# A change to a kernel

A Trainium2 kernel in raw Bass. Each change is traced through the code before it is run; then its result is given, and at the end why.

## The inputs

From the reference program:

~~~python
kernel_name = 'mk_vit_tower_d1_tok_img256_r4_a5154c'
~~~

The reference program's inputs, by name, type and shape:

~~~text
x: float32 [16, 1, 224, 224]
L0_tok_pe_w: float32 [64, 1, 4, 4]
L0_tok_pe_b: float32 [64]
L0_tok_pe_ng: float32 [64]
L0_tok_pe_nb: float32 [64]
L0_tok_n1g: float32 [2, 64]
L0_tok_n1b: float32 [2, 64]
L0_tok_qkv_w: float32 [2, 192, 64]
L0_tok_qkv_b: float32 [2, 192]
L0_tok_rpb: float32 [2, 169, 8]
L0_tok_proj_w: float32 [2, 64, 64]
L0_tok_proj_b: float32 [2, 64]
L0_tok_n2g: float32 [2, 64]
L0_tok_n2b: float32 [2, 64]
L0_tok_w1: float32 [2, 256, 64]
L0_tok_b1: float32 [2, 256]
L0_tok_w2: float32 [2, 64, 256]
L0_tok_b2: float32 [2, 64]
L0_attn_W_fused: float32 [195, 64]
L0_attn_W0: float32 [64, 256]
L0_attn_W1: float32 [256, 64]
L0_attn_P0: float32 [64, 256]
L0_attn_P1: float32 [256, 64]
L0_ffn_gate_w: float32 [64, 8]
L0_ffn_gate_b: float32 [8]
L0_ffn_w1: float32 [8, 64, 256]
L0_ffn_b1: float32 [8, 256]
L0_ffn_w2: float32 [8, 256, 64]
L0_ffn_b2: float32 [8, 64]
~~~

## The kernel

This version passes the check below. Parts that the changes do not touch are left out, as marked.

~~~python
from contextlib import ExitStack
import concourse.bass as bass
from concourse import mybir
F32 = mybir.dt.float32
I32 = mybir.dt.int32
ALU = mybir.AluOpType
ACT = mybir.ActivationFunctionType
AX = mybir.AxisListType
B = 16
C = 64
WS = 7
NW = 8
N = WS * WS
SIDE = NW * WS
NH = 8
HD = C // NH
SHIFT = WS // 2
KEEP = WS - SHIFT
PAIRS = NW // 2
HALF = 64
P = 128
# ... lines 22 to 28 stand in the diff
T = SIDE * SIDE
L = P // B
J = 7
CH = J * L
CHUNKS = T // CH
QKV3 = 3 * C + 3
QUAD = 4
# ... lines 36 to 42 left out
RT = 8
ROUTES = TOKENS // (RT * P)
TILES = ROUTES * RT
PER = 4
# ... lines 47 to 53 left out
class Steps:
    def __init__(self, sem, per):
        self.sem, self.per, self.base, self.n = sem, per, 0, 0
    def start(self, group, done=0):
        self.base, self.n = group * self.per, done
# ... lines 59 to 61 left out
    def wait(self, engine):
        engine.wait_ge(self.sem, self.base + self.n)
# ... lines 64 to 67 left out
        self.half, self.odd, self.g = half, odd, half * 2 + odd
# ... lines 69 to 74 left out
def after(engine, sem, value):
    if not isinstance(value, int) or value > 0:
        engine.wait_ge(sem, value)
# ... lines 78 to 83 left out
def swin_block(nc, k, V, src, dst, moves_of):
    with ExitStack() as ctx:
        def sb(name, shape, dt=F32):
            return ctx.enter_context(nc.sbuf_tensor(f"{name}_{k}", shape, dt))
        def sem(name):
            return nc.alloc_semaphore(f"{name}_{k}")
        banks = [ctx.enter_context(nc.psum_tensor(f"bank{i}_{k}", [P, 512], F32)) for i in range(8)]
        ps_a, ps_pt1, ps_c, ps_d, ps_s0, ps_s1, ps_pt0, ps_o = banks
        ps_s, ps_pt = [ps_s0, ps_s1], [ps_pt0, ps_pt1]
        w_qkv = sb("w_qkv", [P, 3 * C])
        w_proj = sb("w_proj", [P, C])
# ... lines 95 to 101 left out
        ident = sb("ident", [P, P])
        neghalf = sb("neghalf", [P, PAIRS])
        head_mask = sb("head_mask", [C, NH])
        masks = sb("masks", [HALF + N, 3, N])
# ... lines 106 to 108 left out
        patches = sb("patches", [PIX + 1, 2, NW, HALF]) if k == 0 else None
        xa = sb("xa", [P, 2, PAIRS, C])
        xr = sb("xr", [P, 2, PAIRS, C])
        xt = sb("xt", [P, 512])
        kt = sb("kt", [C, 512])
        q_rows = sb("q_rows", [P, 2, NW, HALF])
        k_rows = sb("k_rows", [P, 2, NW, NH, N])
        low_k_rows = sb("low_k_rows", [P, 2, NW, NH, N]) if k else None
        v_blk = sb("v_blk", [P, 2, NW, NH // 2, 2 * HV])
# ... lines 118 to 125 stand in the diff
        xt2 = sb("xt2", [P, 512])
        hid = sb("hid", [P, 2, 512])
        xo = sb("xo", [P, 2, PAIRS, C])
        norms = {}
        for name in ("pe", "ln1", "ln2"):
            norms[name] = dict(
                xc=sb(f"{name}_xc", [P, PAIRS, C]), sq=sb(f"{name}_sq", [P, PAIRS, C]),
                xn=sb(f"{name}_xn", [P, PAIRS, C]), s=sb(f"{name}_s", [P, PAIRS]),
                m=sb(f"{name}_m", [P, PAIRS]), ss=sb(f"{name}_ss", [P, PAIRS]),
                var=sb(f"{name}_var", [P, PAIRS]), rstd=sb(f"{name}_rstd", [P, PAIRS]),
                chain=Steps(sem(f"{name}_chain"), 9 if name == "pe" else 7), rstd_ready=sem(f"{name}_rstd"))
        loaded, zeroed = sem("loaded"), sem("zeroed")
        prep = sem("prep")
        prep_pe = sem("prep_pe")
        prep_act = sem("prep_act")
        row_moved = sem("row_moved")
        x_in = [sem("x_in0"), sem("x_in1")]
        xp_psum = sem("xp_psum")
        xr_ready, xt_psum, xt_ready = sem("xr_ready"), sem("xt_psum"), sem("xt_ready")
        qk_psum, qk_ready, v_psum = sem("qk_psum"), sem("qk_ready"), sem("v_psum")
# ... lines 146 to 152 stand in the diff
        stored = [sem("stored0"), sem("stored1")]
        bias_set = sem("bias_set")
        pe_fold = sem("pe_fold")
        def fill_bias():
            first = k_rows[HALF:HALF + N, 0, 0, :, :]
            for u in range(2):
                for w in range(NW):
                    for low, rows in enumerate((k_rows, low_k_rows)[:k + 1]):
                        kind = 2 * low + (w == NW - 1)
                        out = rows[HALF:HALF + N, u, w, :, :]
                        if k and kind:
                            m = masks[HALF:HALF + N, kind - 1, :].unsqueeze(1).broadcast_to([N, NH, N])
                            nc.vector.tensor_tensor(out, first, m, ALU.add)
# ... lines 166 to 180 stand in the diff
                load(bias_in[:, 0:3 * C], V["qkv_b"][k:k + 1, :])
                load(bias_in[:, 3 * C:], V["b1"][k:k + 1, :])
                with nc.allow_non_contiguous_dma(reason="a column of 64"):
                    load(norm_g[:, 0:1], V["n1g"][k:k + 1, :].rearrange("a c -> c a"))
                    load(norm_g[:, 1:2], V["n2g"][k:k + 1, :].rearrange("a c -> c a"))
                    load(norm_b[:, 0:1], V["n1b"][k:k + 1, :].rearrange("a c -> c a"))
                    load(norm_b[:, 1:2], V["n2b"][k:k + 1, :].rearrange("a c -> c a"))
                if k == 0:
                    load(w_pe[0:PIX, :], V["pe_t"][:, :])
                    load(w_pe[PIX:PIX + 1, :], V["pe_b"].rearrange("(a c) -> a c", a=1))
                    load(pe_gain[:, :], V["pe_ng"].rearrange("(a c) -> a c", a=1).broadcast_to([P, C]))
                    sp.dma_start(pe_shift[:, :], V["pe_nb"].rearrange("(a c) -> a c", a=1).broadcast_to([P, C])).then_inc(loaded, 16)
                sp.wait_ge(prep_act, 1)
                for rq in range(WS):
                    for h in range(NH):
                        base = V["rpb_t"][k, h, :]
                        row0 = HALF + rq * WS
                        src_ap = bass.AP(tensor=base.tensor, offset=base.offset + 13 * rq,
# ... lines 199 to 201 left out
                if k == 1:
                    sp.dma_start(masks[HALF:HALF + N, :, :], V["masks"].rearrange("m q k -> q m k")).then_inc(bias_set, 16)
                sp.wait_ge(prep, 8)
                sp.dma_start(ones_row(w_qkv), folded[:, 0:3 * C]).then_inc(row_moved, 16)
                sp.dma_start(ones_row(w_up), folded[:, 3 * C:]).then_inc(row_moved, 16)
            @block.gpsimd
            def _(pool):
                nc.gpsimd.memset(ident[:, :], 0.0).then_inc(prep_pe, 1)
# ... lines 210 to 221 stand in the diff
                nc.gpsimd.affine_select(out=q2, in_=q2, compare_op=ALU.not_equal, fill=1.0, base=-(N - 1),
                                        pattern=[[0, 2 * NW], [1, HALF]], channel_multiplier=1).then_inc(prep_pe, 1)
            @block.vector
            def _(dve):
                for t in (w_qkv, w_proj, w_up):
                    nc.vector.memset(t[:, :], 0.0).then_inc(zeroed, 1)
                nc.vector.memset(k_rows[:, :, :, :, :], 0.0).then_inc(prep_act, 1)
                if k:
                    nc.vector.memset(low_k_rows[:, :, :, :, :], 0.0).then_inc(prep_act, 1)
                    dve.wait_ge(prep_act, 2)
                nc.vector.memset(v_blk[0:HALF, :, :, :, :], 0.0).then_inc(prep, 1)
# ... lines 233 to 239 stand in the diff
                    dve.wait_ge(prep, 3)
                    nc.vector.memset(patches[:, :, :, :], 1.0).then_inc(prep, 1)
                    dve.wait_ge(prep, 4)
# ... lines 243 to 253 stand in the diff
                nc.vector.tensor_scalar(w_qkv[0:C, :], w_qkv[0:C, :], norm_g[:, 0:1], None, ALU.mult).then_inc(prep, 1)
                nc.vector.tensor_scalar(w_up[0:C, :], w_up[0:C, :], norm_g[:, 1:2], None, ALU.mult).then_inc(prep, 1)
                dve.wait_ge(prep, 8)
                dve.wait_ge(row_moved, 32)
                nc.vector.tensor_scalar(w_qkv[:, 0:C], w_qkv[:, 0:C], float(HD) ** -0.5, None, ALU.mult)
                dve.wait_ge(bias_set, 16 * (WS * NH + (k == 1)))
# ... lines 260 to 266 stand in the diff
            T = norms[name]
            c = T["chain"]
            c.start(group.g)
            c.did(nc.vector.tensor_reduce(T["s"][:, :], x, AX.X, ALU.add))
# ... lines 271 to 273 left out
            c.did(nc.vector.tensor_tensor(T["xc"][:, :, :], x, T["m"][:, :].unsqueeze(2).broadcast_to([P, PAIRS, C]), ALU.subtract))
# ... lines 275 to 280 left out
        def norm_apply(eng, name, group, affine=False):
# ... lines 282 to 286 left out
            c.did(nc.vector.tensor_tensor(out, T["xc"][:, :, :], T["rstd"][:, :].unsqueeze(2).broadcast_to([P, PAIRS, C]), ALU.mult))
            if affine:
                c.wait(eng)
                c.did(nc.vector.tensor_tensor(out, out, pe_gain[:, :].unsqueeze(1).broadcast_to([P, PAIRS, C]), ALU.mult))
# ... lines 291 to 293 left out
                c.did(nc.vector.tensor_tensor(xa[:, group.odd, :, :], out, pe_shift[:, :].unsqueeze(1).broadcast_to([P, PAIRS, C]), ALU.add))
# ... lines 295 to 307 left out
        def sync_load(sp, group):
# ... lines 309 to 313 left out
            else:
# ... lines 315 to 317 left out
                for half in range(2):
                    sp.dma_start(xa[HALF * half:HALF * half + N, u, :, :],
                                 tokens(src[bass.ds(g, 1)].rearrange("g w t c -> (g w) t c"), half)).then_inc(x_in[u], 16)
        def sync_store(sp, group):
            g, u = group.g, group.odd
            sp.wait_ge(out_ready, g + 1)
            for half in range(2):
                sp.dma_start(tokens(dst[bass.ds(g, 1)].rearrange("g w t c -> (g w) t c"), half),
                             xo[HALF * half:HALF * half + N, u, :, :]).then_inc(stored[u], 16)
        def pe_patch(pe, group):
# ... lines 328 to 330 left out
            if isinstance(g, int) and g == 1:
                pe.wait_ge(norms["pe"]["chain"].sem, 3)
            for p in range(PAIRS):
# ... lines 334 to 336 left out
        def pe_transpose(pe, out, x):
            settle(pe)
            for p in range(PAIRS):
                i = nc.tensor.transpose(out[0:C, p * P:(p + 1) * P], x[:, p, :], ident[:, :])
            return i
        def pe_xt(pe, group):
# ... lines 343 to 345 left out
            if k == 0 and not (isinstance(g, int) and g + 1 >= GROUPS):
                pe.wait_ge(norms["pe"]["chain"].sem, (g + 1) * PE_N + 3)
            pe_transpose(pe, ps_a, norms["ln1"]["xn"]).then_inc(xt_psum, 1)
        def pe_qk(pe, group):
            pe.wait_ge(xt_ready, group.g + 1)
            nc.tensor.matmul(ps_a[:, :], w_qkv[:, 0:2 * C], xt[:, :], start=True, stop=True).then_inc(qk_psum, 1)
        def pe_v(pe, group):
            pe.wait_ge(qk_ready, group.g * 2 + 2)
            for p in range(PAIRS):
                i = nc.tensor.matmul(ps_a[:, p * C:(p + 1) * C], xt[:, p * P:(p + 1) * P], w_qkv[:, 2 * C:3 * C],
                                     start=True, stop=True)
            i.then_inc(v_psum, 1)
        def pe_scores(pe, group, p):
# ... lines 359 to 364 left out
            for half in range(2):
                w = 2 * p + half
                i = nc.tensor.matmul(ps_s[p % 2][HALF * half:HALF * half + HALF, 0:KEYS],
                                     q_rows[:, u, w, :],
                                     rows_of(group)[:, u, w, :, :].rearrange("p h n -> p (h n)"),
                                     start=True, stop=True)
            i.then_inc(s_psum, 1)
        def pe_probs_t(pe, group, p):
            g = group.g
            pe.wait_ge(exp_ready, g * 4 + (p + 1))
            after(pe, pt_ready, g * 4 + (p - 1))
            for hp in range(NH // 2):
                i = nc.tensor.transpose(ps_pt[p % 2][:, hp * P:(hp + 1) * P],
                                        probs[:, p % 2, 2 * hp:2 * hp + 2, :].rearrange("p a b -> p (a b)"), ident[:, :])
            i.then_inc(p_psum, 1)
        def pe_pv(pe, group, p):
            g, u = group.g, group.odd
# ... lines 382 to 400 stand in the diff
            for p in range(PAIRS):
                i = nc.tensor.matmul(ps_d[:, p * C:(p + 1) * C], ot[:, p * P:(p + 1) * P], w_proj[:, :],
                                     start=True, stop=True)
            i.then_inc(proj_psum, 1)
        def pe_xt2(pe, group):
            pe.wait_ge(norms["ln2"]["chain"].sem, group.g * LN_N + LN_N)
            pe_transpose(pe, ps_d, norms["ln2"]["xn"]).then_inc(t2_psum, 1)
        def pe_up(pe, group):
            pe.wait_ge(xt2_ready, group.g + 1)
            after(pe, out_ready, group.g)
            for f, bank in enumerate((ps_c, ps_d)):
                nc.tensor.matmul(bank[:, :], w_up[:, f * P:(f + 1) * P], xt2[:, :], start=True, stop=True).then_inc(h_psum, 1)
        def pe_down(pe, group):
            pe.wait_ge(h_ready, group.g * 2 + 2)
            for p in range(PAIRS):
# ... lines 416 to 420 left out
        def act_xt(act, group):
# ... lines 422 to 424 left out
            nc.scalar.copy(xt[0:C, :], ps_a[0:C, :]).then_inc(xt_ready, 1)
        def act_qk(act, group):
# ... lines 427 to 429 left out
            nc.scalar.copy(q_rows[0:C, u, :, :].rearrange("p w q -> p (w q)"), ps_a[0:C, :]).then_inc(qk_ready, 1)
            after(act, k_ready, g * 2)
            nc.scalar.copy(kt[:, :], ps_a[C:2 * C, :]).then_inc(qk_ready, 1)
        def act_exp(act, group, p):
            act.wait_ge(shifted, group.g * 4 + (p + 1))
            nc.scalar.activation(probs[:, p % 2, :, 0:N], probs[:, p % 2, :, 0:N], ACT.Exp).then_inc(exp_ready, 1)
        def act_pt(act, group, p):
            g = group.g
# ... lines 438 to 448 stand in the diff
            after(act, h_psum, g * 2)
            nc.scalar.copy(xt2[0:C, :], ps_d[0:C, :]).then_inc(xt2_ready, 1)
        def act_gelu(act, group):
            g = group.g
            after(act, y_psum, g)
            for f, bank in enumerate((ps_c, ps_d)):
                act.wait_ge(h_psum, g * 2 + (f + 1))
                nc.scalar.activation(hid[:, f, :], bank[:, :], ACT.Gelu).then_inc(h_ready, 1)
        def dve_pe_stats(dve, group):
            dve.wait_ge(xp_psum, group.g + 1)
            norm_stats(dve, "pe", group, ps_a[:, 0:PAIRS * C].rearrange("p (a c) -> p a c", a=PAIRS))
# ... lines 460 to 465 left out
        def dve_shift(dve, group, p):
            g = group.g
            dve.wait_ge(s_psum, g * 4 + (p + 1))
            s = ps_s[p % 2][:, 0:KEYS].rearrange("p (h n) -> p h n", h=NH)
# ... lines 470 to 472 left out
            nc.vector.tensor_tensor(probs[:, p % 2, :, 0:N], s, row_max[:, p % 2, :].unsqueeze(2).broadcast_to([P, NH, N]),
                                    ALU.subtract).then_inc(shifted, 1)
        def dve_v(dve, group):
            g, u = group.g, group.odd
            dve.wait_ge(v_psum, g + 1)
            after(dve, pv_done, g * 4 - 4)
            v = ps_a[:, 0:PAIRS * C].rearrange("p (a h d) -> p a h d", a=PAIRS, d=HD)
            blk = v_blk[:, u, :, :, :].rearrange("p (a w) h d -> p w a h d", w=2)
            for half in range(2):
                rows = v[HALF * half:HALF * half + HALF]
# ... lines 483 to 497 stand in the diff
            dve.wait_ge(xr_ready, g + 1)
            after(dve, x1b_ready, g - 1)
            nc.vector.tensor_tensor(x1[:, u, :, :], xr[:, u, :, :], ps_d[:, 0:PAIRS * C].rearrange("p (a c) -> p a c", a=PAIRS),
                                    ALU.add).then_inc(x1_ready, 1)
# ... lines 502 to 506 left out
        def dve_out(dve, group):
# ... lines 508 to 511 left out
            nc.vector.tensor_tensor(xo[:, u, :, :], x1b[:, u, :, :], ps_c[:, 0:PAIRS * C].rearrange("p (a c) -> p a c", a=PAIRS),
# ... lines 513 to 518 left out
        def pool_x1b(pool, group):
# ... lines 520 to 523 left out
            nc.gpsimd.tensor_tensor(x1b[:, u, :, :], x1[:, u, :, :],
                                    b_down[:, :].unsqueeze(1).broadcast_to([P, PAIRS, C]), ALU.add).then_inc(x1b_ready, 1)
        def pool_keys(pool, group, part):
# ... lines 527 to 533 left out
            for h in range(NH):
# ... lines 535 to 537 left out
        def steps(eng, step):
            def one(group, low):
                def do(piece, by, *rest):
                    other = group.on(by)
                    if isinstance(other.g, int):
                        if not 0 <= other.g < GROUPS:
                            return
                        other.low = other.g >= UNCUT
                    else:
                        other.low = low
                    piece(eng, other, *rest)
                step(do)
            def run(first, last, low=False):
                with eng.Fori(first // 2, last // 2) as i:
                    one(Group(i, 0), low)
                    one(Group(i, 1), low)
            def peel(first, last):
                for g in range(first, last):
                    one(Group(g // 2, g % 2), None)
            start = 2 * BACK
            if k == 0:
                stop = GROUPS - AHEAD - 1
                peel(-AHEAD, start)
                run(start, stop)
                peel(stop, GROUPS + BACK)
            else:
                stop, again, stop2 = UNCUT - AHEAD - 1, UNCUT, GROUPS - AHEAD - 1
# ... lines 565 to 568 left out
                peel(stop2, GROUPS + BACK)
        with nc.Block() as block:
            @block.sync
            def _(sp):
                def at(group):
                    for piece, by in ((sync_load, 3), (sync_store, -2)):
                        other = group.on(by)
                        if not isinstance(other.g, int) or 0 <= other.g < GROUPS:
# ... lines 577 to 589 left out
                def images(i):
                    for j in range(size):
                        at(Group(i * (size // 2) + j // 2, j % 2))
                        for m in range(span):
                            part = j - m * per - LATE
                            if 0 <= part < PARTS:
                                b, ends = i * span + (m - 1), m * per
                                if not isinstance(b, int) or b >= 0:
# ... lines 598 to 606 left out
                for g in range(passes * size, GROUPS + BACK):
                    at(Group(g // 2, g % 2))
                    if g == min(passes * size + LATE, GROUPS + BACK - 1):
                        move(B - 1, passes * size // 2, 0, 0, 1)
                for u in range(2):
                    sp.wait_ge(stored[u], GROUPS // 2 * 32)
                sp.wait_ge(moved, B * len(moves_of(0)) * 16)
            @block.tensor
            def _(pe):
# ... lines 616 to 628 stand in the diff
                    do(pe_probs_t, 0, 3)
                    if k == 0:
                        do(pe_patch, 3)
                    do(pe_pv, 0, 2)
                    do(pe_scores, 1, 1)
                    do(pe_down, -2)
                    do(pe_probs_t, 1, 0)
                    do(pe_pv, 0, 3)
                    do(pe_xt2, -1)
                    do(pe_xt, 2)
                steps(pe, step)
# ... lines 640 to 651 stand in the diff
                    do(act_pt, 1, 0)
                    do(act_xt2, -1)
                    do(act_exp, 1, 1)
                    do(act_xt, 2)
                steps(act, step)
            @block.vector
# ... lines 658 to 668 stand in the diff
                    do(dve_ln1_apply, 2)
                    do(dve_shift, 1, 1)
                    do(dve_ln2_apply, -1)
                    if k == 0:
                        do(dve_pe_stats, 3)
# ... lines 674 to 689 left out
def fast_weights(nc, V, x):
    with ExitStack() as ctx:
        def sb(name, shape, dt=F32):
            return ctx.enter_context(nc.sbuf_tensor("f_" + name, shape, dt))
        def sem(name):
            return ctx.enter_context(nc.semaphore("f_" + name))
        banks = [ctx.enter_context(nc.psum_tensor(f"f_bank{i}", [P, 512], F32)) for i in range(8)]
# ... lines 697 to 700 left out
        ident = sb("ident", [P, P])
# ... lines 702 to 758 left out
        loaded, prep, flag_ready = sem("loaded"), sem("prep"), sem("flag_ready")
# ... lines 760 to 798 left out
        with nc.Block() as block:
            @block.sync
            def _(sp):
                sp.dma_start(w_f[:, :], V["w_fused_t"]).then_inc(loaded, 16)
                for j, names in enumerate((("W0_t", "P0_t"), ("W1", "P1"))):
                    for part, name in enumerate(names):
                        sp.dma_start(w_in[:, j, part, :, :], V[name].rearrange("(h p) c -> p h c", p=P)).then_inc(loaded, 16)
            @block.gpsimd
            def _(pool):
                nc.gpsimd.memset(ident[:, :], 0.0).then_inc(prep, 1)
# ... lines 809 to 813 left out
                nc.gpsimd.affine_select(out=ident[:, :], in_=ident[:, :], compare_op=ALU.not_equal, fill=1.0,
                                        base=0, pattern=[[-1, P]], channel_multiplier=1).then_inc(prep, 1)
                nc.gpsimd.affine_select(out=fold_m[:, :], in_=fold_m[:, :], compare_op=ALU.not_equal, fill=1.0,
                                        base=-C, pattern=[[-1, C]], channel_multiplier=1).then_inc(prep, 1)
                blocks = by_image(same_image[:, :])
                nc.gpsimd.affine_select(out=blocks, in_=blocks, compare_op=ALU.is_ge, fill=0.0, base=0,
                                        pattern=[[-L, B], [0, L]], channel_multiplier=1).then_inc(prep, 1)
                pool.wait_ge(prep, 8)
                nc.gpsimd.affine_select(out=blocks, in_=blocks, compare_op=ALU.is_ge, fill=0.0, base=L - 1,
                                        pattern=[[L, B], [0, L]], channel_multiplier=-1).then_inc(prep, 1)
            @block.vector
            def _(dve):
# ... lines 826 to 842 left out
                nc.vector.tensor_reduce(row_of[:, :], ident[:, :].rearrange("p (j r t) -> p r j t", r=QUAD, t=L), AX.XY, ALU.add)
                nc.vector.tensor_reduce(token_of[:, :], ident[:, :].rearrange("p (b t) -> p t b", t=L), AX.X, ALU.add)
                nc.vector.tensor_tensor(fold_s[:, :], ident[:, 0:C], fold_m[:, :], ALU.add)
                dve.wait_ge(loaded, 16 * 5)
# ... lines 847 to 849 left out
                nc.vector.tensor_copy(s1[:, :, :, 0:C], s_in[:, 1, :, :].unsqueeze(2).broadcast_to([P, 2, B, C]))
                dve.wait_ge(wt_psum, 4)
                nc.vector.tensor_copy(s0_t[0:C, :, :], ps_ht[0:C, 0:F].unsqueeze(1).broadcast_to([C, B, F]))
                nc.vector.tensor_copy(s1_t[0:C, :, :], ps_hr[0:C, 0:F].unsqueeze(1).broadcast_to([C, B, F]))
            @block.tensor
            def _(pe):
                pe.wait_ge(wsum_ready, 2)
                for j, bank in enumerate((ps_ht, ps_hr)):
                    for half in range(2):
                        nc.tensor.transpose(bank[0:C, half * P:half * P + P], s_in[:, j, half, :], ident[:, :]).then_inc(wt_psum, 1)
# ... lines 860 to 888 left out
        with nc.Block() as block:
# ... lines 890 to 904 left out
            def _(pe):
# ... lines 906 to 908 left out
                def main(out, pad, state, order, more=False):
                    for r, j, b in order:
                        last = mm(out[4 * L * j:4 * L * j + 4 * L], window(pad, b), state[:, b, :],
                                  start=(r == 0), stop=(r == QUAD - 1 and not more))
                    return last
                def setup(g):
                    need(pe, now_ready, g * 3 + 3)
                    nc.tensor.transpose(ps_dp[0:C, 0:P], now[:, C:2 * C], ident[:, :])
                    nc.tensor.transpose(ps_dp[0:C, P:2 * P], now[:, 0:C], ident[:, :]).then_inc(kq_psum, 1)
# ... lines 918 to 922 left out
                    for j, x_of in enumerate((now[:, C:2 * C], now[:, 0:C])):
                        for part in range(2):
                            last = mm(ps_q[C * part:C * part + C, j * P:j * P + P], x_of, diag[:, 2 * j + part, :], start=True, stop=True)
                    last.then_inc(scaled_psum, 1)
# ... lines 927 to 939 left out
                def step(g, n):
# ... lines 941 to 944 left out
                    for half, bank in enumerate(h_banks):
                        if n == 0:
                            mm(bank[:, 0:B], h0[:, half * P:half * P + P], columns(ident[:, :], 0), start=True, stop=True).then_inc(ht_psum, 1)
# ... lines 948 to 952 left out
                    for at, (half, (r, j, b)) in enumerate((h, image) for h in range(2) for image in images()):
                        if at % B == 0:
                            need(pe, a_pad_ready, 2 * q + (half + 1))
                        if at == 20:
                            need(pe, a_t_ready, 2 * q + 2)
                            for h in range(2):
                                last = mm(ps_g[:, 0:B], a_t[:, h, :], columns(a_t[:, h, :], n), start=(h == 0), stop=(h == 1))
                            last.then_inc(g_psum, 1)
# ... lines 961 to 963 left out
                        last = mm(ps_pred[4 * L * j:4 * L * j + 4 * L, 0:2 * C], window(a_pad[:, half], b), s1[:, half, b, :],
                                  start=(half == 0 and r == 0), stop=(half == 1 and r == QUAD - 1))
                    last.then_inc(pred_psum, 1)
                    keep_busy(ps_da, 384)
                    need(pe, dp_ready, q + 1)
                    for part in range(2):
                        last = mm(ps_dp[C * part:C * part + C, 0:B], dp[:, :], columns(diag[:, part, :], n), start=True, stop=True)
                    last.then_inc(dpab_psum, 1)
                    mm(ps_lr[0:C, P:P + B], dp[:, :], columns(ident[:, :], n), start=True, stop=True).then_inc(dpt_psum, 1)
# ... lines 973 to 982 left out
                def answers(g):
# ... lines 984 to 988 left out
                    for first in range(0, 8, 4):
                        for e in range(2):
# ... lines 991 to 997 left out
                            for k in range(first, first + 4):
                                b = 2 * pair_of(k) + e
                                rows = slice(4 * L * (b // QUAD), 4 * L * (b // QUAD) + 4 * L)
                                last = mm(flush_banks[k % 4][:, e * F:e * F + F], k_spread[rows, b % QUAD, :], dh[rows, :], start=False, stop=True)
                                if e == 1:
                                    last.then_inc(new_psum, 1)
                    need(pe, a2_ready, g + 1)
                    for half, bank in enumerate((ps_dp, ps_lr)):
                        nc.tensor.transpose(bank[:, 0:P], a2[:, half * P:half * P + P], ident[:, :]).then_inc(a2t_psum, 1)
                    need(pe, a2_pad_act, g + 1)
                    need(pe, a2_pad_dve, g + 1)
                    for half in range(2):
                        last = mm(ps_g[:, 0:P], a_t[:, half, :], a2_pad[:, half, :, 0:L], start=(half == 0), stop=(half == 1))
                    last.then_inc(g3_psum, 1)
# ... lines 1012 to 1020 left out
                def new_states(g):
                    need(pe, d_spread_ready, g + 1)
                    for half in range(2):
# ... lines 1024 to 1028 left out
                        for j in range(QUAD):
                            for r in range(QUAD):
                                b = QUAD * j + r
                                last = mm(flush_banks[j][:, r * P:r * P + P], s1_t[:, b, cut], mix[:, b, :], start=False, stop=(r == QUAD - 1))
                            last.then_inc(new_psum, 1)
                    for k in range(16, 24):
# ... lines 1035 to 1038 left out
                        for e in range(2):
                            for half in range(2):
                                at = e * F + half * P
                                last = nc.tensor.transpose(flush_banks[k % 4][:, at:at + P], s1[:, half, 2 * (k - 16) + e, :], ident[:, :])
                        last.then_inc(new_psum, 1)
                def chunk(pe, i):
                    need(pe, pre.sem, i * pre.per + 7)
                    for j in range(J):
                        nc.tensor.transpose(banks[j // 4][0:C, j % 4 * P:(j % 4 + 1) * P], xn[:, j, :], ident[:, :]).then_inc(xt_psum, 1)
# ... lines 1048 to 1063 left out
            def _(act):
                copy, func = nc.scalar.copy, nc.scalar.activation
                def new_state(g, k):
                    act.wait_ge(new_psum, g * 24 + (k + 2))
                    copy(new_part(k), flush_from(k)).then_inc(new_act, 1)
                def chunk(act, i):
                    act.wait_ge(xt_psum, i * J + J)
                    for j, at in enumerate(range(0, J * P, 512)):
                        some = min(J * P - at, 512)
                        copy(xnt[:, at:at + some], banks[j][0:C, 0:some]).then_inc(xt_ready, 1)
# ... lines 1074 to 1080 left out
                    with act.Fori(0, J) as s:
# ... lines 1082 to 1085 left out
                        copy(now[:, :], pr[:, bass.ds(s, 1), :].rearrange("p j c -> p (j c)")).then_inc(now_ready, 1)
                        copy(cnow[:, :], coef[:, bass.ds(s, 1), :].rearrange("p j c -> p (j c)")).then_inc(now_ready, 1)
                        copy(xnow[:, :], xs[:, bass.ds(s, 1), :].rearrange("p j c -> p (j c)")).then_inc(now_ready, 1)
                        act.wait_ge(kq_psum, g + 1)
                        copy(kq_t[:, :], ps_dp[0:C, 0:2 * P]).then_inc(kq_ready, 1)
                        act.wait_ge(scaled_psum, g + 1)
                        copy(k_pad[:, :, 0:L], by_image(ps_q[:, 0:P])).then_inc(pads_ready, 1)
                        copy(q_pad[:, :, 0:L], by_image(ps_q[:, P:2 * P])).then_inc(pads_ready, 1)
                        act.wait_ge(hr_psum, g * L + 1)
                        copy(h0[:, :], ps_hr[:, 0:F]).then_inc(h0_ready, 1)
                        for n in range(L):
# ... lines 1097 to 1104 left out
                            copy(dp_pad[:, :, n], ps_dp[:, 0:B]).then_inc(dp_pad_ready, 1)
# ... lines 1106 to 1110 left out
                        copy(a2_pad[:, 0, :, 0:L], by_image(ps_dp[:, 0:P])).then_inc(a2_pad_act, 1)
# ... lines 1112 to 1115 left out
            def _(dve):
# ... lines 1117 to 1184 left out
                def setup(g):
                    dve.wait_ge(now_ready, g * 3 + 3)
                    for out, at in ((mask_p, C_AT), (mask_q, C_AT + 1)):
                        tt(by_image(out[:, :]), by_image(same_image[:, :]), cnow[:, at:at + L].unsqueeze(1).broadcast_to([P, B, L]), ALU.mult).then_inc(masks_ready, 1)
# ... lines 1189 to 1279 left out
            def _(pool):
                tt, ts = nc.gpsimd.tensor_tensor, nc.gpsimd.tensor_scalar
                def chunk(pool, i):
# ... lines 1283 to 1286 left out
                    with pool.Fori(0, J) as s:
                        g = i * J + s
                        need(pool, now_ready, g * 3 + 3)
                        for j in range(4):
                            ts(diag[:, j, :], ident[:, :], col(A_P + j), None, ALU.mult).then_inc(diag_ready, 1)
                        for j in range(3):
                            ts(ends[:, j, :], columns(ident[:, :], 0), col(A_END + j), None, ALU.mult).then_inc(ends_ready, 1)
# ... lines 1294 to 1301 left out
                        for j, fold in enumerate((fold_s, fold_m)):
                            tt(mix[:, :, j * C:j * C + C], fold[:, :].unsqueeze(1).broadcast_to([P, B, C]),
                               mix_in[:, j, :].unsqueeze(2).broadcast_to([P, B, C]), ALU.mult).then_inc(mix_ready, 1)
# ... lines 1305 to 1316 left out
        self.g, self.half, self.odd = quad * 4 + r, quad * 2 + r // 2, r % 2
# ... lines 1318 to 1327 left out
def expert_weights(ctx, nc, V):
    def sb(name, shape):
        return ctx.enter_context(nc.sbuf_tensor("w_" + name, shape, F32))
    w1, w2, b2 = sb("w1", [C + 1, E, F]), sb("w2", [P, E, 2, C]), sb("b2", [P, E, C])
    loaded = ctx.enter_context(nc.semaphore("w_loaded"))
    with nc.Block() as block:
        @block.sync
        def _(sp):
            def load(o, i):
                sp.dma_start(o, i).then_inc(loaded, 16)
# ... lines 1338 to 1342 left out
def route(nc, V, x, sorted_rows, table):
    with ExitStack() as ctx:
        def sb(name, shape, dt=F32):
            return ctx.enter_context(nc.sbuf_tensor("r_" + name, shape, dt))
        def sem(name):
            return ctx.enter_context(nc.semaphore("r_" + name))
        banks = [ctx.enter_context(nc.psum_tensor(f"r_bank{i}", [P, 512], F32)) for i in range(8)]
        ps_t, ps_logits, ps_count, ps_sorted, ps_idle = banks[0:2], banks[2:4], banks[4], banks[5:7], banks[7]
        base, jump, slots, weight = table
# ... lines 1352 to 1354 left out
        ident = sb("ident", [P, P])
# ... lines 1356 to 1368 left out
        xt = sb("xt", [C + 1, 2, RT * P])
# ... lines 1370 to 1379 left out
        loaded, prep = sem("loaded"), sem("prep")
        x_in, stored = [sem("x_in0"), sem("x_in1")], [sem("stored0"), sem("stored1")]
        norm = Steps(sem("norm"), 5)
        pick = Steps(sem("pick"), 9)
# ... lines 1384 to 1390 left out
        with nc.Block() as block:
            @block.sync
            def _(sp):
                sp.dma_start(w_gate[0:C, :], V["gate_w"]).then_inc(loaded, 16)
                sp.dma_start(w_gate[C:C + 1, :], V["gate_b"].rearrange("(a e) -> a e", a=1)).then_inc(loaded, 16)
                sp.wait_ge(loaded, 32)
            @block.gpsimd
            def _(pool):
                nc.gpsimd.memset(ident[:, :], 0.0).then_inc(prep, 1)
# ... lines 1400 to 1403 left out
                nc.gpsimd.affine_select(out=ident[:, :], in_=ident[:, :], compare_op=ALU.not_equal, fill=1.0,
                                        base=0, pattern=[[-1, P]], channel_multiplier=1).then_inc(prep, 1)
                nc.gpsimd.affine_select(out=upto[:, :], in_=upto[:, :], compare_op=ALU.is_ge, fill=0.0,
                                        base=0, pattern=[[1, P]], channel_multiplier=-1).then_inc(prep, 1)
# ... lines 1408 to 1444 left out
        def pe_logits(pe, turn):
            u, g = turn.odd, turn.g
            need(pe, pick.sem, (g - 2) * pick.per + 2)
# ... lines 1448 to 1452 left out
        def pe_count(pe, turn):
            need(pe, pick.sem, turn.g * pick.per + 7)
# ... lines 1455 to 1470 left out
        def act_xt(act, turn):
            g, u = turn.g, turn.odd
            after(act, logit_psum, g - 1)
            for half in range(2):
                act.wait_ge(xt_psum, g * 2 + (half + 1))
                nc.scalar.copy(xt[0:C, u, half * 512:half * 512 + 512], ps_t[half][0:C, :]).then_inc(xt_ready, 1)
        def act_exp(act, turn):
            act.wait_ge(pick.sem, turn.g * pick.per + 2)
            nc.scalar.activation(ez[:, :, :], z[:, :, :], ACT.Exp).then_inc(ez_ready, 1)
        def act_pack(act, turn):
# ... lines 1481 to 1483 left out
            nc.scalar.copy(packed[:, u, :, :].rearrange("p t c -> p (t c)"), ps_sorted[u][:, :]).then_inc(packed_ready, 1)
# ... lines 1485 to 1674 left out
def experts(nc, sorted_rows, answers, table, weights):
    with ExitStack() as ctx:
        def sb(name, shape, dt=F32):
            return ctx.enter_context(nc.sbuf_tensor("e_" + name, shape, dt))
        def sem(name):
            return ctx.enter_context(nc.semaphore("e_" + name))
        banks = [ctx.enter_context(nc.psum_tensor(f"e_bank{i}", [P, 512], F32)) for i in range(8)]
        ps_t, ps_h, ps_y = banks[0:2], banks[2:6], banks[6:8]
        w1, w2, b2, loaded = weights
        ident = sb("ident", [P, P])
# ... lines 1685 to 1690 left out
        xt = sb("xt", [C + 1, 2, PER * P])
        hid = sb("hid", [P, 2, 2, PER * P])
        res = sb("res", [P, 2, PER, C])
        prep = sem("prep")
# ... lines 1695 to 1699 left out
        base, jump, _, _ = table
# ... lines 1701 to 1703 left out
        with nc.Block() as block:
            @block.sync
            def _(sp):
                sp.wait_ge(loaded, 16 * 4)
            @block.gpsimd
            def _(pool):
                nc.gpsimd.memset(ident[:, :], 0.0).then_inc(prep, 1)
                pool.wait_ge(prep, 1)
                nc.gpsimd.affine_select(out=ident[:, :], in_=ident[:, :], compare_op=ALU.not_equal, fill=1.0,
                                        base=0, pattern=[[-1, P]], channel_multiplier=1).then_inc(prep, 1)
# ... lines 1714 to 1718 left out
        def steps(eng, step):
            for e in range(E):
                quad0 = e * per_expert // 4
                last = quad0 + per_expert // 4 - 1
# ... lines 1723 to 1777 left out
        def pe_hidden(pe, e, turn):
# ... lines 1779 to 1781 left out
            for half in range(2):
                nc.tensor.matmul(ps_h[2 * u + half][:, :], w1[:, e, half * P:half * P + P], xt[:, u, :], start=True, stop=True).then_inc(h_psum, 1)
# ... lines 1784 to 1792 left out
        def act_xt(act, turn):
# ... lines 1794 to 1796 left out
            nc.scalar.copy(xt[0:C, u, :], ps_t[u][0:C, :]).then_inc(xt_ready, 1)
# ... lines 1798 to 1805 left out
        def dve_bias(dve, e, turn):
# ... lines 1807 to 1809 left out
            tt(res[:, u, :, :], ps_y[u][:, 0:PER * C].rearrange("p (t c) -> p t c", t=PER),
               b2[:, e, :].unsqueeze(1).broadcast_to([P, PER, C]), ALU.add).then_inc(res_ready, 1)
# ... lines 1812 to 1850 left out
def combine(nc, x, answers, out, table):
    with ExitStack() as ctx:
        def sb(name, shape, dt=F32):
            return ctx.enter_context(nc.sbuf_tensor("c_" + name, shape, dt))
        def sem(name):
            return ctx.enter_context(nc.semaphore("c_" + name))
        _, _, slots, weight = table
        got = sb("got", [P, 4, RT, C])
# ... lines 1859 to 1864 left out
        end = Steps(sem("end"), 7)
# ... lines 1866 to 1876 left out
        def act_index(act, turn):
# ... lines 1878 to 1880 left out
            nc.scalar.copy(index[:, r, :], slots[:, bass.ds(g, 1), :].rearrange("p g t -> p (g t)")).then_inc(index_ready, 1)
# ... lines 1882 to 1941 left out
def shift_moves(src, dst):
# ... lines 1943 to 1947 left out
    last = NW - 1
# ... lines 1949 to 1964 left out
def unshift_moves(src, dst):
# ... lines 1966 to 1969 left out
    last = NW - 1
# ... lines 1971 to 1985 left out
        for rows, at in ((slice(0, KEEP), slice(SIDE - KEEP, SIDE)), (slice(KEEP, WS), slice(0, SHIFT))):
# ... lines 1987 to 1991 left out
def move_images(nc, name, image):
    with nc.semaphore(name + "_0") as s0, nc.semaphore(name + "_1") as s1, nc.Block() as block:
# ... lines 1994 to 2005 left out
def vit_tower(nc, V, out):
    def dram(name, shape):
        return nc.dram_tensor(name, shape, F32, kind="Internal").ap()
# ... lines 2009 to 2019 left out
    with ExitStack() as ctx:
        table = [ctx.enter_context(nc.sbuf_tensor("t_" + n, shape, dt)) for n, shape, dt in (
# ... lines 2022 to 2026 left out
def kernel(**inputs):
# ... lines 2028 to 2056 left out
    V = {n: nc.dram_tensor("in_" + n, v.shape, mybir.dt.from_np(v.dtype), kind="ExternalInput").ap()
# ... lines 2058 to 2062 left out
~~~

## The check

Each version is built for the chip and then run in the instruction-level simulator with its race detector on. The run must end, and the outputs must be finite and agree with the reference within bounds. A version can fail by a data race, a semaphore race, a deadlock, NaN or inf, wrong values, a read of memory that it has not written, or a refusal by the build. The simulator fills memory that was never written with NaN and refuses most reads of bytes that still belong to an earlier tile. The race detector takes semaphore waits and drains, with what follows from them, as order. Queue order serves between TensorE's matmuls and transposes, except in the row-tile case below; on another engine it does not order a compute instruction's write after an earlier compute instruction's read, whatever the distance. It also counts as data races, when nothing orders them, two engines on one PSUM bank and 32-partition quadrant, reads included; two matmuls from different row tiles of one tiling mode into one bank and quadrant; and two Pool instructions in which different Q7 cores both read or both write the same 16 partitions, the cores being counted from each operand's start partition. A wait on an engine's compute instruction covers its earlier compute instructions. Most reads of SBUF or PSUM bytes last written under another tensor's name are refused, padding included.

## Change 1, to the kernel above

~~~diff
--- before.py
+++ after.py
@@ -22,7 +22,7 @@
 GROUPS = B * NW
 UNCUT = B * (NW - 1)
 KEYS = NH * N
-HV = HD + 1
+HV = 2 * HD
 F = 4 * C
 EPS = 1e-5
 PIX = 16
@@ -118,8 +118,9 @@
         probs = sb("probs", [P, 2, NH, HALF])
         probs_t = sb("probs_t", [P, 2, NH // 2, P])
         row_max = sb("row_max", [P, 2, NH])
-        rec = sb("rec", [P, PAIRS * NH])
-        oa = sb("oa", [P, PAIRS, C])
+        pick = sb("pick", [P, NH])
+        raw = sb("raw", [P, 512])
+        rec = sb("rec", [P, PAIRS, NH])
         ot = sb("ot", [P, 512])
         x1 = sb("x1", [P, 2, PAIRS, C])
         x1b = sb("x1b", [P, 2, PAIRS, C])
@@ -146,7 +147,7 @@
         v_ready, k_ready = sem("v_ready"), sem("k_ready")
         s_psum, max_ready, shifted, exp_ready = sem("s_psum"), sem("max_ready"), sem("shifted"), sem("exp_ready")
         p_psum, pt_ready, pv_done = sem("p_psum"), sem("pt_ready"), sem("pv_done")
-        rec_ready, oa_ready, ot_psum, ot_ready = sem("rec_ready"), sem("oa_ready"), sem("ot_psum"), sem("ot_ready")
+        raw_ready, sums_psum, rec_ready, share_psum, ot_ready = sem("raw_ready"), sem("sums_psum"), sem("rec_ready"), sem("share_psum"), sem("ot_ready")
         proj_psum, x1_ready, t2_psum, xt2_ready = sem("proj_psum"), sem("x1_ready"), sem("t2_psum"), sem("xt2_ready")
         h_psum, h_ready, y_psum, out_ready = sem("h_psum"), sem("h_ready"), sem("y_psum"), sem("out_ready")
         x1b_ready, moved = sem("x1b_ready"), sem("moved")
@@ -166,15 +167,16 @@
                         elif (u, w) != (0, 0):
                             nc.vector.tensor_copy(out, first)
         with nc.Block() as block:
-            n_loads = 12 if k else 15
+            n_loads = 19 if k else 23
             @block.sync
             def _(sp):
                 def load(out, in_):
                     sp.dma_start(out, in_).then_inc(loaded, 16)
                 sp.wait_ge(zeroed, 3)
                 load(w_qkv[0:C, :], V["qkv_t"][k])
-                load(w_proj[0:C, :], V["proj_t"][k])
-                load(w_proj[C:C + 1, :], V["proj_b"][k:k + 1, :])
+                for h in range(NH):
+                    load(w_proj[h * HV:h * HV + HD, :], V["proj_t"][k, h * HD:h * HD + HD])
+                load(w_proj[HD:HD + 1, :], V["proj_b"][k:k + 1, :])
                 load(w_up[0:C, :], V["w1_t"][k])
                 load(w_down[:, :, :], V["w2_t"][k].rearrange("(f p) c -> p f c", p=P))
                 load(b_down[:, :], V["b2"][k:k + 1, :].broadcast_to([P, C]))
@@ -210,12 +212,15 @@
                 nc.gpsimd.memset(q_rows[:, :, :, :], 0.0).then_inc(prep_pe, 1)
                 nc.gpsimd.memset(neghalf[:, :], -0.5).then_inc(prep_pe, 1)
                 nc.gpsimd.memset(head_mask[:, :], 1.0).then_inc(prep_pe, 1)
-                pool.wait_ge(prep_pe, 4)
+                nc.gpsimd.memset(pick[:, :], 0.0).then_inc(prep_pe, 1)
+                pool.wait_ge(prep_pe, 5)
+                nc.gpsimd.affine_select(out=pick[:, :], in_=pick[:, :], compare_op=ALU.not_equal, fill=1.0,
+                                        base=-HD, pattern=[[-HV, NH]], channel_multiplier=1).then_inc(prep_pe, 1)
                 nc.gpsimd.affine_select(out=ident[:, :], in_=ident[:, :], compare_op=ALU.not_equal, fill=1.0,
                                         base=0, pattern=[[-1, P]], channel_multiplier=1).then_inc(prep_pe, 1)
                 nc.gpsimd.affine_select(out=head_mask[:, :], in_=head_mask[:, :], compare_op=ALU.is_ge, fill=0.0,
                                         base=0, pattern=[[-HD, NH]], channel_multiplier=1).then_inc(prep_pe, 1)
-                pool.wait_ge(prep_pe, 6)
+                pool.wait_ge(prep_pe, 8)
                 nc.gpsimd.affine_select(out=head_mask[:, :], in_=head_mask[:, :], compare_op=ALU.is_ge, fill=0.0,
                                         base=HD - 1, pattern=[[HD, NH]], channel_multiplier=-1).then_inc(prep_pe, 1)
                 q2 = q_rows[HALF:P, :, :, :].rearrange("p u w q -> p (u w) q")
@@ -233,7 +238,7 @@
                 nc.vector.memset(v_blk[HALF:P, :, :, :, :], 0.0).then_inc(prep, 1)
                 nc.vector.memset(probs[:, :, :, :], 0.0)
                 nc.vector.memset(xa[:, :, :, :], 0.0)
-                for t in (xt, ot, xt2):
+                for t in (xt, xt2):
                     nc.vector.memset(t[C:P, :], 1.0)
                 if k == 0:
                     nc.vector.memset(patches[:, :, :, :], 0.0).then_inc(prep, 1)
@@ -243,11 +248,11 @@
                     nc.vector.memset(patches[0:PIX, :, :, :], 0.0)
                 else:
                     nc.vector.memset(masks[0:HALF, :, :], 0.0).then_inc(prep, 1)
-                    nc.vector.memset(rec[:, :], 0.0).then_inc(prep, 1)
+                    nc.vector.memset(raw[:, :], 0.0).then_inc(prep, 1)
                 dve.wait_ge(prep, 4)
                 nc.vector.memset(v_blk[0:HALF, :, :, :, HD:HD + 1], 1.0)
                 nc.vector.memset(v_blk[HALF:P, :, :, :, HV + HD:HV + HD + 1], 1.0)
-                dve.wait_ge(loaded, 16 * (16 if k == 0 else 12))
+                dve.wait_ge(loaded, 16 * n_loads)
                 dve.wait_ge(pe_fold, 1)
                 nc.vector.tensor_tensor(folded[:, 0:3 * C], ps_a[0:1, 0:3 * C], bias_in[:, 0:3 * C], ALU.add).then_inc(prep, 1)
                 nc.vector.tensor_tensor(folded[:, 3 * C:], ps_c[0:1, 0:F], bias_in[:, 3 * C:], ALU.add).then_inc(prep, 1)
@@ -260,7 +265,7 @@
                 fill_bias()
             @block.tensor
             def _(pe):
-                pe.wait_ge(loaded, 16 * (16 if k == 0 else 12))
+                pe.wait_ge(loaded, 16 * n_loads)
                 nc.tensor.matmul(ps_a[0:1, 0:3 * C], norm_b[:, 0:1], w_qkv[0:C, :], start=True, stop=True)
                 nc.tensor.matmul(ps_c[0:1, 0:F], norm_b[:, 1:2], w_up[0:C, :], start=True, stop=True).then_inc(pe_fold, 1)
         def norm_stats(eng, name, group, x):
@@ -382,19 +387,30 @@
             pe.wait_ge(pt_ready, g * 4 + (p + 1))
             if p == 0:
                 pe.wait_ge(v_ready, g + 1)
-                after(pe, oa_ready, g)
+                after(pe, raw_ready, g)
             for half in range(2):
+                w = 2 * p + half
                 for hp in range(NH // 2):
-                    at = (p * 4 + hp) * 2 * HV
-                    i = nc.tensor.matmul(ps_o[HALF * half:HALF * half + HALF, at:at + 2 * HV],
-                                         probs_t[:, p % 2, hp, HALF * half:HALF * half + HALF],
-                                         v_blk[:, u, 2 * p + half, hp, :], start=True, stop=True)
+                    i = nc.tensor.matmul(ps_o[2 * HV * hp:2 * HV * hp + 2 * HV, w * HALF:w * HALF + HALF],
+                                         v_blk[:, u, w, hp, :],
+                                         probs_t[:, p % 2, hp, HALF * half:HALF * half + HALF], start=True, stop=True)
             i.then_inc(pv_done, 1)
-        def pe_ot(pe, group):
+        def pe_sums(pe, group):
             g = group.g
-            pe.wait_ge(oa_ready, g + 1)
+            pe.wait_ge(raw_ready, g + 1)
+            after(pe, rec_ready, g)
+            for p in range(PAIRS):
+                at = KEYS + p * NH
+                i = nc.tensor.matmul(ps_s0[:, at:at + NH], raw[:, p * P:(p + 1) * P], pick[:, :], start=True, stop=True)
+            i.then_inc(sums_psum, 1)
+        def pe_shares(pe, group):
+            g = group.g
+            pe.wait_ge(rec_ready, g + 1)
             after(pe, h_ready, g * 2)
-            pe_transpose(pe, ps_d, oa).then_inc(ot_psum, 1)
+            for p in range(PAIRS):
+                i = nc.tensor.matmul(ps_d[:, p * P:(p + 1) * P], rec[:, p, :].unsqueeze(2).broadcast_to([P, NH, HV]), ident[:, :],
+                                     start=True, stop=True)
+            i.then_inc(share_psum, 1)
         def pe_proj(pe, group):
             g = group.g
             pe.wait_ge(ot_ready, g + 1)
@@ -438,11 +454,11 @@
             act.wait_ge(p_psum, g * 4 + (p + 1))
             after(act, pv_done, g * 4 + (p - 1))
             nc.scalar.copy(probs_t[:, p % 2, :, :].rearrange("p a b -> p (a b)"), ps_pt[p % 2][:, :]).then_inc(pt_ready, 1)
-        def act_ot(act, group):
+        def act_raw(act, group):
             g = group.g
-            act.wait_ge(ot_psum, g + 1)
-            after(act, proj_psum, g)
-            nc.scalar.copy(ot[0:C, :], ps_d[0:C, :]).then_inc(ot_ready, 1)
+            act.wait_ge(pv_done, g * 4 + 4)
+            after(act, ot_ready, g)
+            nc.scalar.copy(raw[:, :], ps_o[:, :]).then_inc(raw_ready, 1)
         def act_xt2(act, group):
             g = group.g
             act.wait_ge(t2_psum, g + 1)
@@ -483,15 +499,16 @@
                 nc.vector.tensor_copy(blk[0:HALF, half, :, :, 0:HD], rows[:, :, 0:NH:2, :])
                 i = nc.vector.tensor_copy(blk[HALF:P, half, :, :, HV:HV + HD], rows[:, :, 1:NH:2, :])
             i.then_inc(v_ready, 1)
-        def dve_oa(dve, group):
+        def dve_rec(dve, group):
             g = group.g
-            dve.wait_ge(pv_done, g * 4 + 4)
-            o = ps_o[:, 0:PAIRS * NH * HV].rearrange("p (a v) -> p a v", v=HV)
-            nc.vector.reciprocal(rec[:, :].unsqueeze(2), o[:, :, HD:HV]).then_inc(rec_ready, 1)
-            dve.wait_ge(rec_ready, g + 1)
-            after(dve, ot_psum, g)
-            nc.vector.tensor_tensor(oa[:, :, :].rearrange("p a (h d) -> p (a h) d", d=HD), o[:, :, 0:HD],
-                                    rec[:, :].unsqueeze(2).broadcast_to([P, PAIRS * NH, HD]), ALU.mult).then_inc(oa_ready, 1)
+            dve.wait_ge(sums_psum, g + 1)
+            after(dve, share_psum, g)
+            nc.vector.reciprocal(rec[:, :, :], ps_s0[:, KEYS:KEYS + PAIRS * NH].rearrange("p (a h) -> p a h", h=NH)).then_inc(rec_ready, 1)
+        def dve_ot(dve, group):
+            g = group.g
+            dve.wait_ge(share_psum, g + 1)
+            after(dve, proj_psum, g)
+            nc.vector.tensor_tensor(ot[:, :], raw[:, :], ps_d[:, :], ALU.mult).then_inc(ot_ready, 1)
         def dve_x1(dve, group):
             g, u = group.g, group.odd
             dve.wait_ge(proj_psum, g + 1)
@@ -616,13 +633,14 @@
                 def step(do):
                     do(pe_scores, 0, 2)
                     do(pe_up, -2)
+                    do(pe_sums, -1)
                     do(pe_qk, 1)
                     do(pe_probs_t, 0, 1)
                     do(pe_pv, 0, 0)
                     do(pe_scores, 0, 3)
                     do(pe_v, 1)
                     do(pe_probs_t, 0, 2)
-                    do(pe_ot, -1)
+                    do(pe_shares, -1)
                     do(pe_pv, 0, 1)
                     do(pe_scores, 1, 0)
                     do(pe_proj, -1)
@@ -640,12 +658,12 @@
             @block.scalar
             def _(act):
                 def step(do):
+                    do(act_raw, -1)
                     do(act_gelu, -2)
                     do(act_qk, 1)
                     do(act_exp, 0, 2)
                     do(act_pt, 0, 1)
                     do(act_pt, 0, 2)
-                    do(act_ot, -1)
                     do(act_exp, 0, 3)
                     do(act_pt, 0, 3)
                     do(act_exp, 1, 0)
@@ -658,11 +676,12 @@
             def _(dve):
                 def step(do):
                     do(dve_shift, 0, 2)
-                    do(dve_oa, -1)
+                    do(dve_rec, -1)
                     if k == 0:
                         do(lambda dve, group: norm_apply(dve, "pe", group, affine=True), 2)
                     do(dve_shift, 0, 3)
                     do(dve_v, 1)
+                    do(dve_ot, -1)
                     do(dve_ln1_stats, 2)
                     do(dve_shift, 1, 0)
                     do(dve_x1, -1)
~~~

### Trace

1. The diff in order.
- HV goes from 9 to 16, so the last axis of `v_blk` is 32.
- SBUF: `pick`, `raw` and a 3-D `rec` are added and `oa` goes.
- Semaphores: `raw_ready`, `sums_psum` and `share_psum` replace `oa_ready` and `ot_psum`.
- `n_loads` becomes 19/23. `w_proj` is loaded in eight strips plus a bias row at HD.
- Pool builds `pick`, with prep_pe waits at 5 and 8.
- The ones fill drops `ot`; for k=1 `raw` is zeroed instead of `rec`.
- `pe_pv` swaps its operands. `pe_ot` becomes `pe_sums` (bank `ps_s0`) and `pe_shares` (bank `ps_d`).
- `act_ot` becomes `act_raw`; `dve_oa` becomes `dve_rec` and `dve_ot`.
- The PE, ACT and DVE step lists are re-ordered to match.

2. Loads. k=1 had 12, of which two were for `w_proj`; now nine are, giving 19. The old k=0 wait was 16, and 16+7=23. The old constant 15 disagrees with that wait, but only the wait's value mattered, and 23 matches the wait plus the seven new strips. The strips follow `sp.wait_ge(zeroed, 3)`, so the zero fill is ordered before them.

3. Pool setup. Five memsets give prep_pe 5, then selects on `pick`, `ident` and `head_mask` give 8. The second `head_mask` select waits for 8. `pick` gets 1 where p - 8 - 16h = 0, that is p = 16h+8: rows 8, 24, ..., 120. All these operands start at partition 0, so the cores agree. Closed.

4. `pe_pv` layout. The output is `ps_o[32hp:32hp+32, 64w:64w+64]`. For p=0, half=0, hp=0 it is rows 0–31, columns 0–63; for p=3, half=1, hp=3 it is rows 96–127, columns 448–511. `lhsT` is [128, 32] and `rhs` is [128, 64]. Together the 32 matmuls fill the whole bank, so `act_raw` reads only written bytes. Head h lies at rows 16h to 16h+7 with its sum at 16h+8, matching the strips of `w_proj`. Each matmul is a one-shot start/stop. They differ in column tile, not row tile, and the Trainium skill's TensorE page allows one quadrant-aligned column tile per output. Closed.

5. Arithmetic. `pe_sums` computes raw.T @ pick, giving [token, head] sums. `pe_shares` uses `rec` repeated 16 times per head as lhsT and the identity as rhs, giving the reciprocal at [16h+j, token]. Then `raw * ps_d` is the normalised output. Row 8 becomes about 1, and `w_proj[HD]` carries the bias. The other sum rows meet zero rows of `w_proj`, and rows 16h+9 to 16h+15 are zero because `v_blk` was zeroed. Values are right.

6. Reuse of `raw` and `ot`. `act_raw` for g waits `ot_ready` >= g, which follows `dve_ot` of g-1, and that follows `share_psum`, `rec_ready` and `sums_psum`. So both readers of `raw` are done. `dve_ot` waits `proj_psum` >= g before rewriting `ot`. `pe_pv` waits `raw_ready` >= g at p=0, so `ps_o` is drained. `dve_ot` takes one PSUM input, which is legal. Closed.

7. Is there a cycle? In the step of group G, `act_raw` for G-1 needs pv_done 4G, issued by PE in the previous step, and ot_ready G-1, issued by DVE in the previous step. `pe_sums` for G-1 needs that `act_raw`, which heads the ACT list. `dve_rec` needs `pe_sums`, `pe_shares` needs `dve_rec`, and `dve_ot` comes after `dve_v`, which needs only `pe_v`, issued earlier. No ring appears.

8. Bank `ps_s0` has a new tenant: columns 392 to 423 for `pe_sums`, beside the scores at 0 to 391 for p=0 and p=2. Byte ranges are disjoint. Does bank sharing matter? The Trainium skill's PSUM page says a different address in the same bank and quadrant still collides, and the check counts it, reads included. So every DVE read of `ps_s0` needs ordering against `pe_sums`.

9. Take G=1. PE issues `do(pe_scores, 0, 2)`, writing `ps_s[0]` and raising `s_psum` to 7, then `pe_up(-2)`, which falls out of range, then `pe_sums(-1)` for group 0. DVE issues `do(dve_shift, 0, 2)`: it waits `s_psum` >= 7 and reads `ps_s0[:, 0:392]` for the subtract into `probs`, ending with `shifted` at 7. Does `pe_sums` wait for that? Its lines are `pe.wait_ge(raw_ready, g + 1)`, here 1, and `after(pe, rec_ready, g)`, with g=0 no wait.

10. Could `raw_ready` carry the order? `act_raw` for group 0 waits `pv_done` >= 4 and nothing else at g=0. It is first in the ACT list, ahead of `act_exp(0, 2)`, the ACT piece that waits for `shifted` 7. So `raw_ready` may be 1 while DVE is still reading. No path runs from the shift to the sums.

11. A middle step, G=10. `pe_sums` for 9 waits raw_ready 10 and rec_ready 9 (`dve_rec` of group 8, previous DVE step). `act_raw` for 9 waits pv_done 40 and ot_ready 9 (`dve_ot` of group 8). `pe_up` for 8 waits xt2_ready 9 and out_ready 8. xt2_ready 9 comes from `act_xt2(-1)` in the previous step. out_ready 8 comes from `dve_out` of group 7, whose place is in a left-out tail of the DVE list. Placed there for this same step, it would follow `dve_shift(1, 0)`, which needs `pe_scores(1, 0)`, after `pe_up`: a cycle the passing kernel could not have. So it belongs to an earlier step, before `dve_shift(0, 2)`. Nothing orders shift 43 before the sums. The left-out waits in `pe_scores` precede the scores being read, so they cannot cover this read either.

12. Two of the other accesses to that bank: `dve_rec` reads `ps_s0`, and the next score write there is `pe_scores(1, 0)`, after `pe_shares`, which waits `rec_ready`. Closed. In `ps_d`, `pe_shares` keeps the `h_ready` wait and `pe_proj` waits `ot_ready`, after `dve_ot` read it. Closed.

13. Weighing. The layout, counts, setup and rings hold. The one fault is PE writing `ps_s0` in `pe_sums` while DVE reads the same bank and quadrants in `dve_shift(0, 2)`, unordered from the first steps on every schedule. The forecast is a data race reported as a PSUM bank conflict.

Verdict before the run: it fails with a data race (chance of passing: 5 in 100).

### Result

The version was refused by the build.

~~~text
AssertionError: matmul: the stationary operand (lhsT) lowers to [[32, 128], [1, 8], [0, 16]], which must be a [K, M] pattern with exactly one free dimension (got 3 dims including the partition dim); slice or rearrange lhsT so its free dims merge (the compiler back end: "RHS AP can only have one free dimension")
  line 566, in one: step(do)
  line 643, in step: do(pe_shares, -1)
  line 565, in do: piece(eng, other, *rest)
  line 411, in pe_shares: i = nc.tensor.matmul(ps_d[:, p * P:(p + 1) * P], rec[:, p, :].unsqueeze(2).broadcast_to([P, NH, HV]), ident[:, :],
~~~

## Trying a fix

The message refuses `lhsT` in `pe_shares`: [[32, 128], [1, 8], [0, 16]] is 128 partitions, eight heads at step 1 and `HV` = 16 repeats at step 0. Those two free dims cannot merge, and a stationary operand needs exactly one. Change 1 set this off by passing `rec[:, p, :]` as a broadcast. The repeats must exist in SBUF: `dve_rec` can write each reciprocal 16 times through a broadcast input, leaving 128 contiguous columns per pair. The other new stationary slices, `v_blk` and `raw`, have one free dim. Steps 8 to 11 also found a fault that this refusal hides: `pe_sums` writes `ps_s0` unordered against `dve_shift(0, 2)`. For group g it needs `shifted` at 4(g+1)+3 = 4g+7, except for the last group, which has no next shift.

~~~diff
--- before.py
+++ after.py
@@ -121,5 +121,5 @@
         pick = sb("pick", [P, NH])
         raw = sb("raw", [P, 512])
-        rec = sb("rec", [P, PAIRS, NH])
+        rec = sb("rec", [P, PAIRS * NH, HV])
         ot = sb("ot", [P, 512])
         x1 = sb("x1", [P, 2, PAIRS, C])
@@ -400,4 +400,6 @@
             pe.wait_ge(raw_ready, g + 1)
             after(pe, rec_ready, g)
+            if not (isinstance(g, int) and g + 1 >= GROUPS):
+                pe.wait_ge(shifted, g * 4 + 7)
             for p in range(PAIRS):
                 at = KEYS + p * NH
@@ -409,5 +411,6 @@
             after(pe, h_ready, g * 2)
             for p in range(PAIRS):
-                i = nc.tensor.matmul(ps_d[:, p * P:(p + 1) * P], rec[:, p, :].unsqueeze(2).broadcast_to([P, NH, HV]), ident[:, :],
+                i = nc.tensor.matmul(ps_d[:, p * P:(p + 1) * P],
+                                     rec[:, p * NH:(p + 1) * NH, :].rearrange("p h v -> p (h v)"), ident[:, :],
                                      start=True, stop=True)
             i.then_inc(share_psum, 1)
@@ -504,5 +507,6 @@
             dve.wait_ge(sums_psum, g + 1)
             after(dve, share_psum, g)
-            nc.vector.reciprocal(rec[:, :, :], ps_s0[:, KEYS:KEYS + PAIRS * NH].rearrange("p (a h) -> p a h", h=NH)).then_inc(rec_ready, 1)
+            nc.vector.reciprocal(rec[:, :, :],
+                                 ps_s0[:, KEYS:KEYS + PAIRS * NH].unsqueeze(2).broadcast_to([P, PAIRS * NH, HV])).then_inc(rec_ready, 1)
         def dve_ot(dve, group):
             g = group.g
~~~

Each pair's stationary operand becomes 128 contiguous columns, in the same head order as before. The new wait orders both reads in `dve_shift(0, 2)` before the sums. That shift heads the DVE step and needs scores issued before `pe_sums`, so no ring should arise; after the last group the `raw_ready` chain passes through the final `act_exp`. `rec` grows by 1,920 bytes per partition, which should fit. Another fault hidden by the refusal, perhaps resting on a left-out wait, is the main risk. Chance of passing: 84 in 100.

The patched version passed the check.

The run confirms that the patched version builds and passes, though it was not run on a chip. The patch cures the refused operand. The `shifted` wait orders the bank reads but was not tested alone; it gives up the overlap of `pe_sums` with that shift, and `rec` grows. "The repeats must exist in SBUF" is too strong: `rec` could be transposed unrepeated, then spread by a second matmul with a constant matrix.

## Why change 1 failed

The deciding rule comes from the message: a matmul's lhsT is a [K, M] pattern with one free dimension. The assertion fires while the kernel is being built, so no race could be reported before it. Before the change no stationary operand printed in `swin_block` was a broadcast: `pe_ot` went through `pe_transpose`, whose data operand is the plain slice `x[:, p, :]`, and the reciprocals were broadcast only as an input of a DVE `tensor_tensor`.

On a chip. The build refuses this version, so no program exists and nothing reaches a chip.

The trace in hindsight. Step 5 went wrong. It took "`rec` repeated 16 times per head as lhsT" and judged only its arithmetic; the pattern of the operand was never written out. The other stationary operands printed in this block are plain slices, or are merged by `rearrange`, as `probs` is in `pe_probs_t`.

Step 13 forecast the race of steps 8 to 11. No run showed it, because the build stopped first and the patched version already has the `shifted` wait. The code supports it: at group 0 nothing printed orders the two reads in `dve_shift(0, 2)` before `pe_sums`. Step 11 leaned on the place of `dve_out`, which is left out. Step 13's "The one fault" was false, because the refused operand in `pe_shares` is a fault of its own.

Step 7 said that `dve_v` "needs only `pe_v`". That is false: it also has `after(dve, pv_done, g * 4 - 4)`. In the step of group G this asks for `pv_done` 4G, which `pe_pv` raises in the step before, so the conclusion that no ring appears is not changed.

To carry over. When a change gives a matmul a new view as lhsT, broadcast or not, write out its step and count pairs and merge the free axes that can merge. Outside `perf_mode=DoubleRow`, exactly one free dimension must remain. A step-0 repeat inside a step-1 axis leaves two, which this build refuses, so check this before any ordering.
